# Rescheduled attention and feed-forward phases: wider PSUM rotation for transposed scores, earlier operand stacking and output projection, W1 low-part split moved to GpSimd

A Trainium2 kernel in raw Bass, reviewed for correctness before it was run.

## The reference

~~~python
import numpy as np
import jax
import jax.numpy as jnp
def _softmax(x, axis=-1):
    return jax.nn.softmax(x, axis=axis)
def _gelu(x):
    return jax.nn.gelu(x, approximate=True)
def _silu(x):
    return jax.nn.silu(x)
def _sigmoid(x):
    return jax.nn.sigmoid(x)
def _layernorm(x, axis=-1, eps=1e-05):
    m = jnp.mean(x, axis=axis, keepdims=True)
    v = jnp.var(x, axis=axis, keepdims=True)
    return (x - m) / jnp.sqrt(v + eps)
def _scatter_add(tgt, idx, src, axis=0):
    return tgt.at[idx].add(src)
def _segment_sum(src, seg, n):
    return jax.ops.segment_sum(src, seg, n)
kernel_name = 'mk_lm_tower_d1_tok_ids1024_r4_1a863f'
def setup_inputs(seed: int=0):
    np.random.seed(seed)
    _w = jnp.asarray
    def _rec_inputs():
        import jax
        import jax.numpy as jnp
        _rk = jax.random.key(seed)
        x = jax.random.randint(jax.random.fold_in(_rk, 1), (4, 512), 0, 256, jnp.int32)
        return x
    x = _rec_inputs()
    def _L0_tok_setup():
        import jax, jax.numpy as jnp
        import numpy as np
        B, T, V = (8, 512, 256)
        key = jax.random.key(seed)
        k1, k2, k3, k4, k5 = jax.random.split(key, 5)
        idx = jax.random.randint(k1, (B, T), 0, V)
        v = 0.02 * jax.random.normal(k2, (T, 1), dtype=jnp.float32)
        Wk = 0.02 * jax.random.normal(k3, (V, V), dtype=jnp.float32)
        Wq = 0.02 * jax.random.normal(k4, (V, V), dtype=jnp.float32)
        Wv = 0.02 * jax.random.normal(k5, (V, V), dtype=jnp.float32)
        return {'idx': idx, 'v': v, 'Wk': Wk, 'Wq': Wq, 'Wv': Wv}
    _L0_tok_all = _L0_tok_setup()
    _L0_tok_in = {k: v for k, v in _L0_tok_all.items() if k in ('v', 'Wk', 'Wq', 'Wv')}
    del _L0_tok_all
    def _L0_attn_setup():
        import jax, jax.numpy as jnp
        import numpy as np
        EMBED = 256
        HEADS = 16
        HEAD_DIM = EMBED // HEADS
        key = jax.random.key(seed)
        k1, k2, k3, k4, k5 = jax.random.split(key, 5)
        scale = 1.0 / np.sqrt(EMBED)
        return {'x': jax.random.normal(k1, (4, 512, EMBED), dtype=jnp.float32), 'qkv_w': jax.random.uniform(k2, (3 * EMBED, EMBED), minval=-scale, maxval=scale, dtype=jnp.float32), 'qkv_b': jax.random.uniform(k3, (3 * EMBED,), minval=-scale, maxval=scale, dtype=jnp.float32), 'out_w': jax.random.uniform(k4, (EMBED, EMBED), minval=-scale, maxval=scale, dtype=jnp.float32), 'out_b': jax.random.uniform(k5, (EMBED,), minval=-scale, maxval=scale, dtype=jnp.float32)}
    _L0_attn_all = _L0_attn_setup()
    _L0_attn_in = {k: v for k, v in _L0_attn_all.items() if k in ('qkv_w', 'qkv_b', 'out_w', 'out_b')}
    del _L0_attn_all
    def _L0_ffn_setup():
        import jax, jax.numpy as jnp
        import numpy as np
        LORA_DIM = 16
        LORA_TOKEN_INDEX = 1
        B, S, D, H = (4, 512, 256, 1024)
        key = jax.random.key(seed)
        ks = jax.random.split(key, 6)
        x = jax.random.normal(ks[0], (B, S, D), dtype=jnp.float32)
        W1 = jax.random.normal(ks[1], (H, D), dtype=jnp.float32) * 0.02
        b1 = jnp.zeros((H,), dtype=jnp.float32)
        W2 = jax.random.normal(ks[2], (D, H), dtype=jnp.float32) * 0.02
        b2 = jnp.zeros((D,), dtype=jnp.float32)
        scale = jnp.asarray(0.001, dtype=jnp.float32)
        return {'x': x, 'W1': W1, 'b1': b1, 'W2': W2, 'b2': b2, 'scale': scale}
    _L0_ffn_all = _L0_ffn_setup()
    _L0_ffn_in = {k: v for k, v in _L0_ffn_all.items() if k in ('W1', 'b1', 'W2', 'b2', 'scale')}
    del _L0_ffn_all
    return {'x': x, 'L0_tok_v': _L0_tok_in['v'], 'L0_tok_Wk': _L0_tok_in['Wk'], 'L0_tok_Wq': _L0_tok_in['Wq'], 'L0_tok_Wv': _L0_tok_in['Wv'], 'L0_attn_qkv_w': _L0_attn_in['qkv_w'], 'L0_attn_qkv_b': _L0_attn_in['qkv_b'], 'L0_attn_out_w': _L0_attn_in['out_w'], 'L0_attn_out_b': _L0_attn_in['out_b'], 'L0_ffn_W1': _L0_ffn_in['W1'], 'L0_ffn_b1': _L0_ffn_in['b1'], 'L0_ffn_W2': _L0_ffn_in['W2'], 'L0_ffn_b2': _L0_ffn_in['b2'], 'L0_ffn_scale': _L0_ffn_in['scale']}
def reference(x, L0_tok_v, L0_tok_Wk, L0_tok_Wq, L0_tok_Wv, L0_attn_qkv_w, L0_attn_qkv_b, L0_attn_out_w, L0_attn_out_b, L0_ffn_W1, L0_ffn_b1, L0_ffn_W2, L0_ffn_b2, L0_ffn_scale):
    import jax
    import jax.numpy as jnp
    def _L0_tok_ref(idx, v, Wk, Wq, Wv):
        import jax, jax.numpy as jnp
        import numpy as np
        B, T, V = (8, 512, 256)
        Tn = v.shape[0]
        Vn = Wk.shape[0]
        e = jax.nn.one_hot(idx, Vn, dtype=jnp.float32)
        pos = jnp.arange(Tn)
        rel = jnp.clip(pos[:, None] - pos[None, :], 0)
        pos_embd = jnp.tril(v[rel, 0])
        layer_one = jnp.einsum('ts,bsv->btv', pos_embd, e)
        K = layer_one @ Wk.T
        Q = e @ Wq.T
        attention = jnp.einsum('btv,bsv->bts', Q, K)
        causal = jnp.tril(jnp.ones((Tn, Tn), dtype=bool))
        masked_attention = jnp.where(causal, attention, 0.0)
        output = jnp.einsum('bts,bsv->btv', masked_attention, e @ Wv.T)
        logits = output + 0.001
        return logits
    def _L0_attn_ref(x, qkv_w, qkv_b, out_w, out_b):
        import jax, jax.numpy as jnp
        import numpy as np
        EMBED = 256
        HEADS = 16
        HEAD_DIM = EMBED // HEADS
        b, n, _ = x.shape
        qkv = (jnp.einsum('bne,fe->bnf', x, qkv_w) + qkv_b).reshape(b, n, 3, HEADS, HEAD_DIM)
        q, k, v = (qkv[:, :, 0], qkv[:, :, 1], qkv[:, :, 2])
        scores = jnp.einsum('bnhd,bmhd->bhnm', q, k) / jnp.sqrt(jnp.float32(HEAD_DIM))
        attn = jax.nn.softmax(scores, axis=-1)
        out = jnp.einsum('bhnm,bmhd->bnhd', attn, v).reshape(b, n, EMBED)
        return jnp.einsum('bne,fe->bnf', out, out_w) + out_b
    def _L0_ffn_ref(x, W1, b1, W2, b2, scale):
        import jax, jax.numpy as jnp
        import numpy as np
        LORA_DIM = 16
        LORA_TOKEN_INDEX = 1
        B, S, D, H = (4, 512, 256, 1024)
        Bx, Sx, Dx = x.shape
        Hx = W1.shape[0]
        lt = jax.lax.dynamic_slice_in_dim(x, LORA_TOKEN_INDEX, LORA_DIM, axis=1)
        even = lt[:, ::2, :]
        odd = lt[:, 1::2, :]
        m1 = (even[:, :4, :, None] * odd[:, :4, None, :]).reshape(Bx, Hx, Dx)
        m2 = (even[:, 4:, :, None] * odd[:, 4:, None, :]).reshape(Bx, Dx, Hx)
        h = jnp.einsum('bsd,hd->bsh', x, W1) + scale * jnp.einsum('bsd,bhd->bsh', x, m1) + b1
        h = jax.nn.gelu(h, approximate=False)
        out = jnp.einsum('bsh,oh->bso', h, W2) + scale * jnp.einsum('bsh,boh->bso', h, m2) + b2
        return out
    h = _L0_tok_ref(x, L0_tok_v, L0_tok_Wk, L0_tok_Wq, L0_tok_Wv)
    h = h + _L0_attn_ref(_layernorm(h, axis=-1), L0_attn_qkv_w, L0_attn_qkv_b, L0_attn_out_w, L0_attn_out_b)
    h = h + _L0_ffn_ref(_layernorm(h, axis=-1), L0_ffn_W1, L0_ffn_b1, L0_ffn_W2, L0_ffn_b2, L0_ffn_scale)
    return h
_drawn_inputs = setup_inputs
def setup_inputs(seed=0):
    import zlib
    import numpy as np
    out = dict(_drawn_inputs(seed))
    spreads = {'L0_ffn_b1': (0.0, 0.1), 'L0_ffn_b2': (0.0, 0.1)}
    factors = {}
    for name, (base, spread) in spreads.items():
        noise = np.random.default_rng([zlib.crc32(name.encode()), seed]).standard_normal(out[name].shape)
        drawn = base * np.exp(spread * noise) if base else spread * noise
        out[name] = jnp.asarray(drawn.astype(out[name].dtype))
    for name, factor in factors.items():
        out[name] = (out[name] * factor).astype(out[name].dtype)
    return out
~~~

## The kernel before

This version passed the check below.

Parts that the change does not touch are left out, as marked.

~~~python
from contextlib import ExitStack
from itertools import islice
import numpy as np
import concourse.bass as bass
from concourse import mybir
F32 = mybir.dt.float32
F32R = mybir.dt.float32r
I32 = mybir.dt.int32
ALU = mybir.AluOpType
ACT = mybir.ActivationFunctionType
AX = mybir.AxisListType
P = 128
B, T = 4, 512
D = 256
HID = 1024
HEADS, HD = 16, 16
NT = T // P
ND = D // P
NH = HID // P
GH = 4
NG = HEADS // GH
GR = GH * HD
VW = 32
MAXROW = 96
STK = MAXROW + 2
SLOTS = 3
LEAD = 24
EPS = 1e-5
PROBS = 4
RING = 3
def tower_kernel(nc, A):
    ctx = ExitStack()
    with ctx:
        def sb(name, shape, dt=F32):
            return ctx.enter_context(nc.sbuf_tensor(name, shape, dt))
        def sem(name):
            return ctx.enter_context(nc.semaphore(name))
        ident = sb("ident", [P, P])
        causal = sb("causal", [P, P])
        iota_free = sb("iota_free", [P, D])
# ... lines 41 to 78 left out
        hidT = [sb(f"hidT_{c}", [P, RING, T], F32R) for c in "hl"]
        def cut(pool, at, *shape):
            n = int(np.prod(shape))
            names = " ".join(f"d{i}" for i in range(len(shape)))
# ... lines 83 to 94 left out
        w1_full = probs[:, 0:2048].rearrange("p (j n) -> p j n", j=ND)
        w2_full = probs[:, 2048:4096].rearrange("p (k n) -> p k n", k=NH)
        gelu = probs[:, 4096:8192].rearrange("p (k n) -> p k n", k=NH)
        wstage = probs[:, :]
        def pb(name, shape):
            return ctx.enter_context(nc.psum_tensor(name, shape, F32))
        bank = [pb(f"bank{n}", [P, T])[:, :] for n in range(8)]
        QG, MIX, EV, ATT, TOK = (0, 1, 2, 3), (0, 1), (2, 3, 0, 1), (2, 3, 0, 1), (2, 3, 0, 1)
        TURN, QK, V = ((2, 3), (4, 5), (2, 3)), (0, 1, 6, 7), (2, 3)
        SUM, UP = (0, 1, 6, 7), (2, 3, 4, 5)
        def max_bank(n):
            return (4 if n < LEAD else 3) + n % 3
        idx_in = sem("idx_in")
        cols_in = sem("cols_in")
        small_loaded = sem("small_loaded")
        w_loaded = [sem(f"w_loaded{i}") for i in range(4)]
        consts = sem("consts")
        split_h, split_l = sem("split_h"), sem("split_l")
        g_made, g_split_h = sem("g_made"), sem("g_split_h")
        v_set, stacks_set = sem("v_set"), sem("stacks_set")
        idx_ready = sem("idx_ready")
        S = {n: sem(n) for n in (
            "onehot_made", "qg_sum", "mix_sum", "ev_sum", "qg_made", "mix_h", "mix_l", "ev_made",
            "att_sum", "att_masked", "att_h", "att_l", "tok_sum", "tok_made",
            "tok_eps", "tok_rstd", "tok_normed", "h_eps", "h_rstd", "h_normed", "turned", "xT_h", "xT_l", "odd_made",
# ... lines 120 to 129 left out
        def seq_waits(eng, b, ahead=0):
            def wait(name, k):
                eng.wait_ge(S[name], b * COUNT[name] + (ahead * COUNT[name] + k))
            return wait
        COUNT = dict(
            onehot_made=6, qg_sum=4, mix_sum=2, ev_sum=4, qg_made=4, mix_h=2, mix_l=2, ev_made=4,
# ... lines 136 to 145 left out
        SPLITS = [(toep, 0, T, 0), (wvT, T, ND * D, 0), (wqkvT, 1024, ND * 3 * D, 1), (woT, 2560, ND * D, 1)]
# ... lines 147 to 151 left out
        def _(sp):
            sp.dma_start(idx_row[:, :], A["idx"][0].partition_broadcast(P)).then_inc(idx_in, 16)
            sp.dma_start(idx_col_i[:, :], A["idx_cols"]).then_inc(cols_in, 16)
            sp.dma_start(wstage[:, 3072:3584].rearrange("p (k n) -> p k n", k=ND),
                         A["wq"].rearrange("(k p) n -> p k n", p=P)).then_inc(w_loaded[2], 16)
            sp.dma_start(wstage[:, 3584:4096].rearrange("p (k n) -> p k n", k=ND),
                         A["wk"].rearrange("(k p) n -> p k n", p=P)).then_inc(w_loaded[2], 16)
            sp.dma_start(wstage[:, 0:T], bass.AP(A["v_pad"].tensor, 0, [[1, P], [1, T]])).then_inc(w_loaded[0], 16)
            sp.dma_start(wstage[:, T:1024].rearrange("p (k n) -> p k n", k=ND),
                         A["wvT"].rearrange("(k p) n -> p k n", p=P)).then_inc(w_loaded[0], 16)
            sp.dma_start(wstage[:, 1024:2560].rearrange("p (k n) -> p k n", k=ND),
                         A["wqkvT"].rearrange("(k p) n -> p k n", p=P)).then_inc(w_loaded[1], 16)
            sp.dma_start(wstage[:, 2560:3072].rearrange("p (k n) -> p k n", k=ND),
                         A["woT"].rearrange("(k p) n -> p k n", p=P)).then_inc(w_loaded[1], 16)
            sp.dma_start(qk_bias[:, :], A["qk_bias"]).then_inc(small_loaded, 16)
            sp.dma_start(v_bias[:, :], A["v_bias"].partition_broadcast(P)).then_inc(small_loaded, 16)
            sp.dma_start(out_bias[:, :], A["out_bias"].partition_broadcast(P)).then_inc(small_loaded, 16)
            sp.dma_start(b1_col[:, :], A["b1_col"]).then_inc(small_loaded, 16)
            sp.dma_start(b2_row[:, :], A["b2"].partition_broadcast(P)).then_inc(small_loaded, 16)
            sp.dma_start(scale[:, :], A["scale"].partition_broadcast(P)).then_inc(small_loaded, 16)
            sp.sem_inc(h_free, 1)
            sp.wait_ge(S["onehot_made"], ND)
            sp.dma_start(idx_row[:, :], A["idx"][1].partition_broadcast(P)).then_inc(idx_in, 16)
            sp.wait_ge(stacks_set, 2)
            with sp.Fori(0, B) as b:
                wait = seq_waits(sp, b)
                def stack(g):
                    fb, at = g // 2, GR * (g % 2)
                    for dst, f, parts in ((k_stack, 2 + fb, (0, 1, 0)), (q_stack, fb, (0, 0, 1))):
                        for slot, part in enumerate(parts):
                            sp.dma_start(f32(dst[HD * slot:HD * (slot + 1), g % SLOTS, :]),
                                         f32(qk[part][at:at + GR, f, :])).then_inc(stack_in[g], 16)
                def stack_max(g):
                    wait("max_h", g + 1)
                    wait("max_l", g + 1)
                    for part in range(2):
                        sp.dma_start(f32(q_stack[MAXROW + part:MAXROW + part + 1, g % SLOTS, :]),
                                     f32(neg_max[part][:, g % 2, :])).then_inc(max_in[g], 16)
                seq_waits(sp, b, 1)("onehot_made", ND)
                sp.dma_start(idx_row[:, :], A["idx"][b + 2].partition_broadcast(P)).then_inc(idx_in, 16)
                wait("qk_h", 2)
                wait("qk_l", 2)
                stack(0)
                stack(1)
                wait("qk_h", 4)
                wait("qk_l", 4)
                stack(2)
                stack_max(0)
                stack_max(1)
                wait("scoresT", GH * NT)
                stack(3)
                stack_max(2)
                stack_max(3)
                wait("pv_done", NG * NT - PROBS + 1)
                sp.dma_start(w1_full, A["w1T"]).then_inc(w1_in, 16)
                wait("pv_done", NG * NT - PROBS + 2)
                sp.dma_start(w2_full, A["w2T"]).then_inc(w2_in, 16)
                for i in range(NT):
                    wait("out_made", i + 1)
                    sp.dma_start(A["out"][b, P * i:P * (i + 1), :], h[:, i, :]).then_inc(h_free, 16)
            sp.wait_ge(h_free, 64 * B + 1)
        @block.gpsimd
        def _(pool):
            pool.memset(ident[:, :], 0.0).then_inc(consts, 1)
            pool.memset(causal[:, :], 1.0).then_inc(consts, 1)
            pool.memset(minus_half[:, :], -0.5).then_inc(consts, 1)
            pool.iota(iota_free[:, :], [[1, D]], base=0, channel_multiplier=0,
                      allow_small_or_imprecise_dtypes=True).then_inc(consts, 1)
            pool.iota(row_id[:, :], [[P, ND]], base=0, channel_multiplier=1,
                      allow_small_or_imprecise_dtypes=True).then_inc(consts, 1)
            pool.wait_ge(consts, 5)
            pool.affine_select(out=ident[:, :], in_=ident[:, :], compare_op=ALU.not_equal, fill=1.0,
                               base=0, pattern=[[-1, P]], channel_multiplier=1).then_inc(consts, 1)
            pool.affine_select(out=causal[:, :], in_=causal[:, :], compare_op=ALU.is_ge, fill=0.0,
                               base=0, pattern=[[1, P]], channel_multiplier=-1).then_inc(consts, 1)
            for n, (dst, at, width, load) in enumerate(SPLITS):
                pool.wait_ge(w_loaded[load], 32)
                pool.tensor_scalar(flat(dst[0]), wstage[:, at:at + width], 1.0, 0.0, ALU.mult, ALU.add)\
                    .then_inc(split_h, 1)
            pool.memset(v_ext[:, :, :, HD:VW], 0.0).then_inc(v_set, 1)
            pool.wait_ge(v_set, 1)
            pool.memset(v_ext[:, :, :, HD:HD + 1], 1.0).then_inc(v_set, 1)
            pool.memset(f32(q_stack[0:MAXROW, :, :]), 0.0).then_inc(stacks_set, 1)
            pool.memset(f32(k_stack[0:STK, :, :]), 1.0).then_inc(stacks_set, 1)
            pool.wait_ge(small_loaded, 16 * 6)
            def inverse_std(wait, norm):
                wait(f"{norm}_eps", 1)
                pool.tensor_tensor(rstd[:, :], var_eps[:, :], minus_half[:, :], ALU.pow)\
                    .then_inc(S[f"{norm}_rstd"], 1)
            inverse_std(seq_waits(pool, 0), "tok")
            with pool.Fori(0, B) as b:
                wait = seq_waits(pool, b)
                pool.wait_ge(h_free, b * 64 + 1)
                for i in range(NT):
                    wait("tok_made", i + 1)
                    pool.tensor_tensor(h[:, i, :], tok[:, i, :], out_bias[:, :], ALU.add)\
                        .then_inc(S["bias_added"], 1)
                inverse_std(seq_waits(pool, b, 1), "tok")
                inverse_std(wait, "h")
                wait("h_normed", NT)
                for i in range(NT):
                    pool.tensor_tensor(h[:, i, :], h[:, i, :], b2_row[:, :], ALU.add)\
                        .then_inc(S["b2_added"], 1)
        @block.scalar
        def _(act):
            for j in range(ND):
                act.wait_ge(g_made, j + 1)
                act.activation(g_mat[0][:, j, :], bank[j][:, 0:D], ACT.Copy).then_inc(g_split_h, 1)
            def tok_operands_high(wait):
                for j in range(ND):
                    for part in range(2):
                        wait("qg_sum", 2 * j + part + 1)
                        act.activation(qgT[part][:, j, :], bank[QG[2 * j + part]], ACT.Copy).then_inc(S["qg_made"], 1)
                for j in range(ND):
                    wait("mix_sum", j + 1)
                    act.activation(mixT[0][:, j, :], bank[MIX[j]], ACT.Copy).then_inc(S["mix_h"], 1)
                for i in range(NT):
                    wait("ev_sum", i + 1)
                    act.activation(ev[:, i, :, :], bank[EV[i]], ACT.Copy).then_inc(S["ev_made"], 1)
                for k in range(NT):
                    wait("att_masked", k + 1)
                    act.activation(att[0][:, tri[k]:tri[k] + T - P * k], bank[ATT[k]][:, P * k:T], ACT.Copy)\
                        .then_inc(S["att_h"], 1)
            def tok_out(wait, i):
                wait("tok_sum", i + 1)
                act.activation(tok[:, i, :], bank[TOK[i]][:, 0:D], ACT.Copy, bias=0.001)\
                    .then_inc(S["tok_made"], 1)
            def turned_high(wait, n, j):
                wait("turned", ND * n + j + 1)
                act.activation(xT[0][:, j, :], bank[TURN[n][j]], ACT.Copy).then_inc(S["xT_h"], 1)
            first = seq_waits(act, 0)
            tok_operands_high(first)
            for i in range(NT):
                tok_out(first, i)
            for j in range(ND):
                turned_high(first, 0, j)
            act.wait_ge(small_loaded, 16 * 6)
            with act.Fori(0, B) as b:
                wait, wait_next = seq_waits(act, b), seq_waits(act, b, 1)
                for n, f in enumerate((2, 0, 3, 1)):
                    wait("qk_sum", n + 1)
                    act.activation(qk[0][:, f, :], bank[QK[n]], ACT.Identity, bias=qk_bias[:, f:f + 1])\
                        .then_inc(S["qk_h"], 1)
                def max_high(g):
                    wait("max_turned", g + 1)
                    act.activation(neg_max[0][:, g % 2, :], bank[7][0:GH * NT, 0:P], ACT.Copy, scale=-1.0)\
                        .then_inc(S["max_h"], 1)
                tok_operands_high(wait_next)
                wait("bias_added", NT)
                tok_out(wait_next, 0)
                max_high(0)
                for i in range(1, NT):
                    tok_out(wait_next, i)
                for s in range(NG * NT):
                    g, kb = s // NT, s % NT
                    for i in range(GH):
                        n = GH * s + i
                        wait("scoresT", n + 1)
                        if s >= PROBS and i == 0:
                            wait("pv_done", s - PROBS + 1)
                        act.activation(probs_ring[:, s % PROBS, i, :], bank[n % 3], ACT.Exp,
                                       scale=float(HD) ** -0.5).then_inc(S["exped"], 1)
                        if i == 1 and kb == 2 and g + 1 < NG:
                            max_high(g + 1)
                        if i == 1 and kb == 1 and g >= 1:
                            wait("pv_done", NT * g)
                            act.activation(attT[:, :], bank[6], ACT.Copy).then_inc(S["attT_made"], 1)
                    if s == 12:
                        turned_high(wait, 1, 0)
                act.activation(table_switch[:, 0:1], minus_half[:, 0:1], ACT.Gelu)
                wait("pv_done", NT * NG)
                act.activation(attT[:, :], bank[6], ACT.Copy).then_inc(S["attT_made"], 1)
                turned_high(wait, 1, 1)
                for j in range(ND):
                    turned_high(wait, 2, j)
                for i in range(4):
                    wait("w1_made", i + 1)
                    cols = slice(D * i, D * (i + 1))
                    act.activation(w1_now[0][:, :, cols], w1_full[:, :, cols], ACT.Copy).then_inc(S["w1_h"], 1)
                def w2_high(j):
                    wait("w2_made", j + 1)
                    act.activation(w2_now[0][:, j::ND, :], w2_full[:, j::ND, :], ACT.Copy).then_inc(S["w2_h"], 1)
                def hidden_high(k):
                    if k >= RING:
                        wait("hid_used", k - RING + 1)
                    act.wait_ge(S["gelu_made"], b * NH + k + 1)
                    act.activation(hidT[0][:, k % RING, :], gelu[:, k, :], ACT.Copy).then_inc(S["hid_h"], 1)
                for k in range(NH):
                    wait("hid_sum", k + 1)
# ... lines 341 to 351 left out
        def _(dve):
# ... lines 353 to 406 left out
            def turned_low(wait, n, j):
                wait("xT_h", ND * n + j + 1)
                dve.tensor_tensor(xT[1][:, j, :], bank[TURN[n][j]], f32(xT[0][:, j, :]),
                                  ALU.subtract).then_inc(S["xT_l"], 1)
            def values(wait, i):
                wait("v_sum", i // 2 + 1)
                dve.tensor_tensor(
                    v_ext[:, i, :, 0:HD],
                    bank[V[i // 2]][:, D * (i % 2):D * (i % 2 + 1)].rearrange("p (h d) -> p h d", d=HD),
                    v_bias[:, :].rearrange("p (h d) -> p h d", d=HD), ALU.add).then_inc(S["v_made"], 1)
            first = seq_waits(dve, 0)
            for j in range(ND):
# ... lines 419 to 439 left out
            with dve.Fori(0, B) as b:
                wait, wait_next = seq_waits(dve, b), seq_waits(dve, b, 1)
                for n, f in enumerate((2, 0, 3, 1)):
                    wait("qk_h", n + 1)
                    dve.scalar_tensor_tensor(out=qk[1][:, f, :], in0=bank[QK[n]],
                                             scalar=qk_bias[:, f:f + 1], in1=f32(qk[0][:, f, :]),
                                             op0=ALU.add, op1=ALU.subtract).then_inc(S["qk_l"], 1)
                def max_of(n):
                    g = n // (GH * NT)
                    at = n % (GH * NT)
                    wait("scores", n + 1)
                    dve.reduce_max(row_max[:, g % 2, at:at + 1], bank[max_bank(n)], axis=AX.X)\
                        .then_inc(S["reduced"], 1)
                def max_low(g):
                    wait("max_h", g + 1)
                    dve.scalar_tensor_tensor(out=neg_max[1][:, g % 2, :], in0=bank[7][0:GH * NT, 0:P], scalar=-1.0,
                                             in1=f32(neg_max[0][:, g % 2, :]), op0=ALU.mult, op1=ALU.subtract)\
                        .then_inc(S["max_l"], 1)
                def normalise(g):
                    wait("att_turned", g + 1)
                    o = bank[7].rearrange("p (n h w) -> p n h w", n=NT, h=GH)
                    dve.reciprocal(inv_sum[:, :, :], o[:, :, :, HD]).then_inc(S["recip"], 1)
                    wait("recip", g + 1)
                    dve.tensor_tensor(
                        xn[:, :, GR * g:GR * (g + 1)].rearrange("p n (h d) -> p n h d", h=GH), o[:, :, :, 0:HD],
                        inv_sum[:, :, :].unsqueeze(3).broadcast_to([P, NT, GH, HD]), ALU.mult)\
                        .then_inc(S["att_out"], 1)
                def w1_low(i):
                    wait("w1_h", i + 1)
                    cols = slice(D * i, D * (i + 1))
                    dve.tensor_tensor(w1_now[1][:, :, cols], w1_full[:, :, cols], f32(w1_now[0][:, :, cols]),
                                      ALU.subtract).then_inc(S["w1_l"], 1)
                MG = GH * NT
                for j in range(ND):
                    max_of(j)
                    mix_low(wait_next, j)
                for n in range(2, 6):
                    max_of(n)
                for k in range(NT):
                    att_mask(wait_next, k)
                    max_of(6 + 2 * k)
                    if k:
                        att_low(wait_next, k - 1)
                    max_of(7 + 2 * k)
                att_low(wait_next, NT - 1)
                for n in range(14, NG * MG):
                    max_of(n)
                    if n % MG == 2 and n > MG:
                        max_low(n // MG - 1)
                    if n == 3 * MG:
                        normalise(0)
                normalise(1)
                max_low(NG - 1)
                turned_low(wait, 1, 0)
                for i in range(NT):
                    row_stats(wait_next, tok, "tok_made", i)
                variance("tok")
                normalise(2)
                apply_norm(wait_next, tok_n, tok, "tok")
                normalise(3)
                turned_low(wait, 1, 1)
                for i in range(NT):
                    wait("bias_added", i + 1)
                    wait("proj_sum", i + 1)
                    dve.tensor_tensor(h[:, i, :], bank[i][:, 0:D], h[:, i, :], ALU.add).then_inc(S["resid"], 1)
                    if i:
# ... lines 506 to 512 left out
                    dve.tensor_scalar(odd_scaled[:, j, :], bank[2 + j][:, 2:18:2], scale[:, 0:1], None, ALU.mult)\
                        .then_inc(S["odd_made"], 1)
                wait("odd_made", ND)
                dve.wait_ge(w1_in, b * 16 + 16)
                for i in range(4):
                    wait("bcast", i // 2 + 1)
                    for j in range(ND):
                        last = dve.scalar_tensor_tensor(
                            out=w1_full[:, j, D * i:D * (i + 1)], in0=bank[6 + i // 2][:, D * (i % 2):D * (i % 2 + 1)],
                            scalar=odd_scaled[:, j, i:i + 1], in1=w1_full[:, j, D * i:D * (i + 1)],
                            op0=ALU.mult, op1=ALU.add)
                    last.then_inc(S["w1_made"], 1)
                    if i:
                        w1_low(i - 1)
                w1_low(3)
                def w2_fold(j):
                    for i in range(4):
                        wait("bcast", 2 + i // 2 + 1)
                        last = dve.scalar_tensor_tensor(
                            out=w2_full[:, j::ND, 64 * i:64 * (i + 1)],
                            in0=bank[i // 2][:, D * (i % 2):D * (i % 2 + 1)].rearrange("p (q r) -> p r q", r=4),
                            scalar=odd_scaled[:, j, 4 + i:5 + i], in1=w2_full[:, j::ND, 64 * i:64 * (i + 1)],
                            op0=ALU.mult, op1=ALU.add)
                    last.then_inc(S["w2_made"], 1)
                def w2_low(j):
                    wait("w2_h", j + 1)
                    dve.tensor_tensor(w2_now[1][:, j::ND, :], w2_full[:, j::ND, :], f32(w2_now[0][:, j::ND, :]),
                                      ALU.subtract).then_inc(S["w2_l"], 1)
                dve.wait_ge(w2_in, b * 16 + 16)
                w2_fold(0)
# ... lines 543 to 545 left out
                for k in range(NH):
# ... lines 547 to 553 left out
                    dve.tensor_tensor(hidT[1][:, k % RING, :], gelu[:, k, :], f32(hidT[0][:, k % RING, :]),
                                      ALU.subtract).then_inc(S["hid_l"], 1)
                for j in range(ND):
                    turned_low(wait_next, 0, j)
# ... lines 558 to 565 left out
        def _(pe):
            def split_product(out, lhs, rhs, inner):
                passes = [(k, a, c) for k in range(inner) for a, c in ((0, 0), (0, 1), (1, 0))]
                for n, (k, a, c) in enumerate(passes):
# ... lines 570 to 572 left out
            wk = wstage[:, 3584:4096].rearrange("p (k n) -> p k n", k=ND)
            pe.wait_ge(w_loaded[2], 32)
            for j in range(ND):
                for k in range(ND):
                    last = pe.matmul(bank[j][:, 0:D], wq[:, k, P * j:P * (j + 1)], wk[:, k, :],
                                     start=(k == 0), stop=(k == ND - 1))
                last.then_inc(g_made, 1)
            def qg_product(j, part):
                for k in range(ND):
                    last = pe.matmul(bank[QG[2 * j + part]], g_mat[part][:, k, P * j:P * (j + 1)],
                                     onehotT[:, k, :], start=(k == 0), stop=(k == ND - 1))
                last.then_inc(S["qg_sum"], 1)
            def mix_product(wait, j):
                wait("qg_made", j + 1)
# ... lines 587 to 592 left out
            def ev_product(wait, i):
# ... lines 594 to 597 left out
                for part in range(2):
                    for k in range(ND):
                        last = pe.matmul(bank[EV[i]][:, D * part:D * (part + 1)],
                                         onehotT[:, k, P * i:P * (i + 1)], wvT[part][:, k, :],
                                         start=(k == 0), stop=(k == ND - 1))
                last.then_inc(S["ev_sum"], 1)
            def att_product(wait, k):
                wait("ev_made", k + 1)
                wait("mix_l", ND)
                split_product(bank[ATT[k]][:, P * k:T], lambda a, j: mixT[a][:, j, P * k:P * (k + 1)],
                              lambda c, j: qgT[c][:, j, P * k:T], ND).then_inc(S["att_sum"], 1)
            def tok_product(wait, i):
                wait("att_h", i + 1)
                wait("att_l", i + 1)
                split_product(bank[TOK[i]][:, 0:D],
                              lambda a, k: att[a][:, tri[k] + P * (i - k):tri[k] + P * (i - k + 1)],
                              lambda c, k: ev[:, k, c, :], i + 1).then_inc(S["tok_sum"], 1)
            pe.wait_ge(split_l, ND + 2)
            pe.wait_ge(consts, 7)
            first = seq_waits(pe, 0)
            first("onehot_made", 6)
            for j in range(ND):
# ... lines 620 to 629 left out
            def turn(n, src, j, wait_block=None):
                for i in range(NT):
                    if wait_block:
                        wait_block(i)
                    last = pe.transpose(bank[TURN[n][j]][:, P * i:P * (i + 1)],
                                        src[:, i, P * j:P * (j + 1)], ident[:, :])
                last.then_inc(S["turned"], 1)
            def value_products(wait):
                wait("xT_h", ND)
                wait("xT_l", ND)
                for i in range(NT):
                    last = split_product(bank[V[i // 2]][:, D * (i % 2):D * (i % 2 + 1)],
                                         lambda a, k: xT[a][:, k, P * i:P * (i + 1)],
                                         lambda c, k: wqkvT[c][:, k, 2 * D:3 * D], ND)
                    if i % 2:
                        last.then_inc(S["v_sum"], 1)
            first("tok_normed", NT)
            for j in range(ND):
                turn(0, tok_n, j)
            pe.wait_ge(split_l, ND + len(SPLITS))
            pe.wait_ge(v_set, 2)
            value_products(first)
            with pe.Fori(0, B) as b:
                wait, wait_next = seq_waits(pe, b), seq_waits(pe, b, 1)
                for n, f in enumerate((2, 0, 3, 1)):
                    split_product(bank[QK[n]], lambda a, k: wqkvT[a][:, k, P * f:P * (f + 1)],
                                  lambda c, k: xT[c][:, k, :], ND).then_inc(S["qk_sum"], 1)
                def scores_for_max(n):
                    g, hd, i = n // (GH * NT), n // NT % GH, n % NT
                    if n == 2:
                        wait("qk_l", 3)
                    elif n >= 3:
                        wait("reduced", n - 2 if n < LEAD else n - 1)
                    if n % (GH * NT) == 0:
                        pe.wait_ge(stack_in[g], b * 96 + 96)
                    at = T * hd
                    pe.matmul(bank[max_bank(n)], q_stack[0:80, g % SLOTS, at + P * i:at + P * (i + 1)],
                              k_stack[0:80, g % SLOTS, at:at + T], start=True, stop=True).then_inc(S["scores"], 1)
                def turn_max(g):
                    wait("reduced", GH * NT * (g + 1))
                    if g == 0:
                        wait("qk_h", 4)
                        wait("qk_l", 4)
                    elif g == 1:
                        wait("max_l", 1)
                    else:
                        wait("att_out", g - 1)
                    pe.transpose(bank[7][0:GH * NT, 0:P], row_max[:, g % 2, :], ident[:, :])\
                        .then_inc(S["max_turned"], 1)
                def scoresT_block(s, i):
                    g, kb, n = s // NT, s % NT, GH * s + i
                    if kb == 0 and i == 0:
                        pe.wait_ge(max_in[g], b * 32 + 32)
                    if n == 0:
                        wait_next("tok_made", NT)
                    elif n >= 3:
                        wait("exped", n - 2)
                    pe.matmul(bank[n % 3], k_stack[0:STK, g % SLOTS, T * i + P * kb:T * i + P * (kb + 1)],
                              q_stack[0:STK, g % SLOTS, T * i:T * (i + 1)], start=True, stop=True)\
                        .then_inc(S["scoresT"], 1)
                def weigh_values(s):
                    g, kb = s // NT, s % NT
                    if s == 0:
                        wait("reduced", LEAD)
                    wait("exped", GH * (s + 1))
                    if kb == 0 and g >= 1:
                        wait("attT_made", g)
                    for i in range(GH):
                        last = pe.matmul(bank[6][VW * i:VW * (i + 1), :], v_ext[:, kb, GH * g + i, :],
                                         probs_ring[:, s % PROBS, i, :], start=(kb == 0), stop=(kb == NT - 1))
                    last.then_inc(S["pv_done"], 1)
                def turn_out(g):
                    wait("attT_made", g + 1)
# ... lines 703 to 706 left out
                    for i in range(NT):
                        last = pe.transpose(bank[7][:, P * i:P * (i + 1)], attT[:, P * i:P * (i + 1)], ident[:, :])
                    last.then_inc(S["att_turned"], 1)
                MG = GH * NT
                left = iter(range(NG * MG))
                def more_scores(count):
                    for n in islice(left, count):
                        scores_for_max(n)
                wait_next("onehot_made", 6)
                wait("qk_l", 2)
                wait("v_made", NT)
                for j in range(ND):
                    for part in range(2):
                        qg_product(j, part)
                for j in range(ND):
                    mix_product(wait_next, j)
                    more_scores(1)
                for i in range(NT):
                    ev_product(wait_next, i)
                    more_scores(1)
                for k in range(NT):
                    att_product(wait_next, k)
                    more_scores(2)
                tok_product(wait_next, 0)
                more_scores(4)
                turn_max(0)
                for i in range(1, NT):
                    tok_product(wait_next, i)
                    more_scores(2)
                for s in range(NG * NT):
                    g, kb = s // NT, s % NT
                    for i in range(GH):
                        scoresT_block(s, i)
                        more_scores(1)
                        if i == 1 and kb == 2 and g + 1 < NG:
                            turn_max(g + 1)
                    if kb == 1 and g >= 1:
                        turn_out(g - 1)
                    if s:
                        weigh_values(s - 1)
                    if s == 12:
                        wait("att_out", 2)
                        wait("reduced", NG * MG)
                        turn(1, xn, 0)
                weigh_values(NG * NT - 1)
                turn_out(NG - 1)
                wait("att_out", NG)
                turn(1, xn, 1)
                wait("xT_h", 2 * ND)
                wait("xT_l", 2 * ND)
                for i in range(NT):
                    split_product(bank[i][:, 0:D], lambda a, k: xT[a][:, k, P * i:P * (i + 1)],
                                  lambda c, k: woT[c][:, k, :], ND).then_inc(S["proj_sum"], 1)
                turn(2, xn, 0, lambda i: wait("h_normed", i + 1))
                turn(2, xn, 1)
                for n, to in enumerate((6, 7, 0, 1)):
                    for i in range(2):
                        token = 2 * (2 * n + i) + 1
                        last = pe.matmul(bank[to][:, D * i:D * (i + 1)], ident[:, token:token + 1].broadcast_to([P, P]), xn[:, 0, :],
                                         start=True, stop=True)
                    last.then_inc(S["bcast"], 1)
                wait("xT_h", 3 * ND)
                wait("xT_l", 3 * ND)
                wait("odd_made", ND)
                def up(k):
                    if k % 2 == 0:
                        wait("w1_h", k // 2 + 1)
                        wait("w1_l", k // 2 + 1)
                    if k >= 4:
                        wait("gelu_made", k - 3)
                    split_product(bank[UP[k % 4]], lambda a, j: w1_now[a][:, j, P * k:P * (k + 1)],
                                  lambda c, j: xT[c][:, j, :], ND).then_inc(S["hid_sum"], 1)
                AHEAD = 4
                for k in range(AHEAD):
                    up(k)
                for k in range(NH):
# ... lines 783 to 787 left out
                    for i in range(NT):
                        for n, (a, c) in enumerate(((0, 0), (0, 1), (1, 0))):
                            last = pe.matmul(bank[SUM[i]][:, 0:D],
                                             hidT[a][:, k % RING, P * i:P * (i + 1)], w2_now[c][:, k, :],
                                             start=(k == 0 and n == 0), stop=(k == NH - 1 and n == 2))
                    last.then_inc(S["hid_used"], 1)
                    if k + AHEAD < NH:
                        up(k + AHEAD)
# ... lines 796 to 818 left out
def kernel(**inputs):
# ... lines 820 to 826 left out
    for name, a in laid.items():
        a = np.ascontiguousarray(a)
        arrays[f"in_{name}_dram"] = a
        A[name] = nc.dram_tensor(f"in_{name}_dram", a.shape, mybir.dt.from_np(a.dtype), kind="ExternalInput").ap()
    A["out"] = nc.dram_tensor("out_dram", (B, T, D), F32, kind="ExternalOutput").ap()
# ... lines 832 to 835 left out
~~~

## The change

The change shortens stalls in the per-sequence loop without altering the arithmetic. Once all maximum scores are reduced, the transposed scores rotate over five PSUM banks instead of three. The first half of the output projection runs before the last attention group is turned, and the first group's key rows are stacked as soon as their projection is ready. The low part of the W1 split moves from the Vector engine to GpSimd, and the maximum, normalise and turn steps are re-timed to match.

~~~diff
--- before.py
+++ after.py
@@ -24,8 +24,9 @@
 MAXROW = 96
 STK = MAXROW + 2
 SLOTS = 3
 LEAD = 24
+WIDE = 44
 EPS = 1e-5
 PROBS = 4
 RING = 3
 def tower_kernel(nc, A):
@@ -103,8 +104,10 @@
         TURN, QK, V = ((2, 3), (4, 5), (2, 3)), (0, 1, 6, 7), (2, 3)
         SUM, UP = (0, 1, 6, 7), (2, 3, 4, 5)
         def max_bank(n):
             return (4 if n < LEAD else 3) + n % 3
+        def scoresT_bank(n):
+            return n % 3 if n < WIDE else (2, 0, 1, 3, 5)[(n - WIDE) % 5]
         idx_in = sem("idx_in")
         cols_in = sem("cols_in")
         small_loaded = sem("small_loaded")
         w_loaded = [sem(f"w_loaded{i}") for i in range(4)]
@@ -174,33 +177,41 @@
             sp.dma_start(idx_row[:, :], A["idx"][1].partition_broadcast(P)).then_inc(idx_in, 16)
             sp.wait_ge(stacks_set, 2)
             with sp.Fori(0, B) as b:
                 wait = seq_waits(sp, b)
-                def stack(g):
-                    fb, at = g // 2, GR * (g % 2)
-                    for dst, f, parts in ((k_stack, 2 + fb, (0, 1, 0)), (q_stack, fb, (0, 0, 1))):
-                        for slot, part in enumerate(parts):
-                            sp.dma_start(f32(dst[HD * slot:HD * (slot + 1), g % SLOTS, :]),
-                                         f32(qk[part][at:at + GR, f, :])).then_inc(stack_in[g], 16)
+                def k_rows(g):
+                    for slot, part in enumerate((0, 1, 0)):
+                        sp.dma_start(f32(k_stack[HD * slot:HD * (slot + 1), g % SLOTS, :]),
+                                     f32(qk[part][GR * (g % 2):GR * (g % 2 + 1), 2 + g // 2, :])).then_inc(stack_in[g], 16)
+                def q_rows(g):
+                    for slot, part in enumerate((0, 0, 1)):
+                        sp.dma_start(f32(q_stack[HD * slot:HD * (slot + 1), g % SLOTS, :]),
+                                     f32(qk[part][GR * (g % 2):GR * (g % 2 + 1), g // 2, :])).then_inc(stack_in[g], 16)
                 def stack_max(g):
                     wait("max_h", g + 1)
                     wait("max_l", g + 1)
                     for part in range(2):
                         sp.dma_start(f32(q_stack[MAXROW + part:MAXROW + part + 1, g % SLOTS, :]),
                                      f32(neg_max[part][:, g % 2, :])).then_inc(max_in[g], 16)
                 seq_waits(sp, b, 1)("onehot_made", ND)
                 sp.dma_start(idx_row[:, :], A["idx"][b + 2].partition_broadcast(P)).then_inc(idx_in, 16)
+                wait("qk_h", 1)
+                wait("qk_l", 1)
+                k_rows(0)
                 wait("qk_h", 2)
                 wait("qk_l", 2)
-                stack(0)
-                stack(1)
+                q_rows(0)
+                k_rows(1)
+                q_rows(1)
                 wait("qk_h", 4)
                 wait("qk_l", 4)
-                stack(2)
+                k_rows(2)
+                q_rows(2)
                 stack_max(0)
                 stack_max(1)
                 wait("scoresT", GH * NT)
-                stack(3)
+                k_rows(3)
+                q_rows(3)
                 stack_max(2)
                 stack_max(3)
                 wait("pv_done", NG * NT - PROBS + 1)
                 sp.dma_start(w1_full, A["w1T"]).then_inc(w1_in, 16)
@@ -247,8 +258,13 @@
                     pool.tensor_tensor(h[:, i, :], tok[:, i, :], out_bias[:, :], ALU.add)\
                         .then_inc(S["bias_added"], 1)
                 inverse_std(seq_waits(pool, b, 1), "tok")
                 inverse_std(wait, "h")
+                for i in range(4):
+                    wait("w1_h", i + 1)
+                    cols = slice(D * i, D * (i + 1))
+                    pool.tensor_tensor(w1_now[1][:, :, cols], w1_full[:, :, cols], f32(w1_now[0][:, :, cols]),
+                                       ALU.subtract).then_inc(S["w1_l"], 1)
                 wait("h_normed", NT)
                 for i in range(NT):
                     pool.tensor_tensor(h[:, i, :], h[:, i, :], b2_row[:, :], ALU.add)\
                         .then_inc(S["b2_added"], 1)
@@ -297,20 +313,20 @@
                     act.activation(neg_max[0][:, g % 2, :], bank[7][0:GH * NT, 0:P], ACT.Copy, scale=-1.0)\
                         .then_inc(S["max_h"], 1)
                 tok_operands_high(wait_next)
                 wait("bias_added", NT)
-                tok_out(wait_next, 0)
-                max_high(0)
-                for i in range(1, NT):
+                for i in range(NT):
+                    if i == 2:
+                        max_high(0)
                     tok_out(wait_next, i)
                 for s in range(NG * NT):
                     g, kb = s // NT, s % NT
                     for i in range(GH):
                         n = GH * s + i
                         wait("scoresT", n + 1)
                         if s >= PROBS and i == 0:
                             wait("pv_done", s - PROBS + 1)
-                        act.activation(probs_ring[:, s % PROBS, i, :], bank[n % 3], ACT.Exp,
+                        act.activation(probs_ring[:, s % PROBS, i, :], bank[scoresT_bank(n)], ACT.Exp,
                                        scale=float(HD) ** -0.5).then_inc(S["exped"], 1)
                         if i == 1 and kb == 2 and g + 1 < NG:
                             max_high(g + 1)
                         if i == 1 and kb == 1 and g >= 1:
@@ -463,13 +479,8 @@
                     dve.tensor_tensor(
                         xn[:, :, GR * g:GR * (g + 1)].rearrange("p n (h d) -> p n h d", h=GH), o[:, :, :, 0:HD],
                         inv_sum[:, :, :].unsqueeze(3).broadcast_to([P, NT, GH, HD]), ALU.mult)\
                         .then_inc(S["att_out"], 1)
-                def w1_low(i):
-                    wait("w1_h", i + 1)
-                    cols = slice(D * i, D * (i + 1))
-                    dve.tensor_tensor(w1_now[1][:, :, cols], w1_full[:, :, cols], f32(w1_now[0][:, :, cols]),
-                                      ALU.subtract).then_inc(S["w1_l"], 1)
                 MG = GH * NT
                 for j in range(ND):
                     max_of(j)
                     mix_low(wait_next, j)
@@ -483,11 +494,11 @@
                     max_of(7 + 2 * k)
                 att_low(wait_next, NT - 1)
                 for n in range(14, NG * MG):
                     max_of(n)
-                    if n % MG == 2 and n > MG:
+                    if n % MG == 3 and n > MG:
                         max_low(n // MG - 1)
-                    if n == 3 * MG:
+                    if n == 3 * MG - 1:
                         normalise(0)
                 normalise(1)
                 max_low(NG - 1)
                 turned_low(wait, 1, 0)
@@ -521,11 +532,8 @@
                             out=w1_full[:, j, D * i:D * (i + 1)], in0=bank[6 + i // 2][:, D * (i % 2):D * (i % 2 + 1)],
                             scalar=odd_scaled[:, j, i:i + 1], in1=w1_full[:, j, D * i:D * (i + 1)],
                             op0=ALU.mult, op1=ALU.add)
                     last.then_inc(S["w1_made"], 1)
-                    if i:
-                        w1_low(i - 1)
-                w1_low(3)
                 def w2_fold(j):
                     for i in range(4):
                         wait("bcast", 2 + i // 2 + 1)
                         last = dve.scalar_tensor_tensor(
@@ -658,9 +666,9 @@
                     g, hd, i = n // (GH * NT), n // NT % GH, n % NT
                     if n == 2:
                         wait("qk_l", 3)
                     elif n >= 3:
-                        wait("reduced", n - 2 if n < LEAD else n - 1)
+                        wait("reduced", n - 2)
                     if n % (GH * NT) == 0:
                         pe.wait_ge(stack_in[g], b * 96 + 96)
                     at = T * hd
                     pe.matmul(bank[max_bank(n)], q_stack[0:80, g % SLOTS, at + P * i:at + P * (i + 1)],
@@ -682,10 +690,12 @@
                         pe.wait_ge(max_in[g], b * 32 + 32)
                     if n == 0:
                         wait_next("tok_made", NT)
                     elif n >= 3:
-                        wait("exped", n - 2)
-                    pe.matmul(bank[n % 3], k_stack[0:STK, g % SLOTS, T * i + P * kb:T * i + P * (kb + 1)],
+                        wait("exped", n - 2 if n < WIDE + 3 else n - 4)
+                    if n == WIDE:
+                        wait("reduced", NG * MG)
+                    pe.matmul(bank[scoresT_bank(n)], k_stack[0:STK, g % SLOTS, T * i + P * kb:T * i + P * (kb + 1)],
                               q_stack[0:STK, g % SLOTS, T * i:T * (i + 1)], start=True, stop=True)\
                         .then_inc(S["scoresT"], 1)
                 def weigh_values(s):
                     g, kb = s // NT, s % NT
@@ -726,14 +736,13 @@
                     more_scores(1)
                 for k in range(NT):
                     att_product(wait_next, k)
                     more_scores(2)
-                tok_product(wait_next, 0)
-                more_scores(4)
-                turn_max(0)
-                for i in range(1, NT):
+                for i in range(NT):
+                    if i == 2:
+                        turn_max(0)
                     tok_product(wait_next, i)
-                    more_scores(2)
+                    more_scores(2 if i < 2 else 3)
                 for s in range(NG * NT):
                     g, kb = s // NT, s % NT
                     for i in range(GH):
                         scoresT_block(s, i)
@@ -745,19 +754,26 @@
                     if s:
                         weigh_values(s - 1)
                     if s == 12:
                         wait("att_out", 2)
-                        wait("reduced", NG * MG)
                         turn(1, xn, 0)
                 weigh_values(NG * NT - 1)
+                def project(k, i):
+                    for n, (a, c) in enumerate(((0, 0), (0, 1), (1, 0))):
+                        last = pe.matmul(bank[i][:, 0:D], xT[a][:, k, P * i:P * (i + 1)], woT[c][:, k, :],
+                                         start=(k == 0 and n == 0), stop=(k == ND - 1 and n == 2))
+                    return last
+                wait("xT_h", ND + 1)
+                wait("xT_l", ND + 1)
+                for i in range(NT):
+                    project(0, i)
                 turn_out(NG - 1)
                 wait("att_out", NG)
                 turn(1, xn, 1)
                 wait("xT_h", 2 * ND)
                 wait("xT_l", 2 * ND)
                 for i in range(NT):
-                    split_product(bank[i][:, 0:D], lambda a, k: xT[a][:, k, P * i:P * (i + 1)],
-                                  lambda c, k: woT[c][:, k, :], ND).then_inc(S["proj_sum"], 1)
+                    project(1, i).then_inc(S["proj_sum"], 1)
                 turn(2, xn, 0, lambda i: wait("h_normed", i + 1))
                 turn(2, xn, 1)
                 for n, to in enumerate((6, 7, 0, 1)):
                     for i in range(2):
~~~

## The check

The check is the build for the chip, then a run in the instruction-level simulator with its race detector on. The run must end, and the outputs must be finite and agree with the reference within bounds. The ways it can end:

A. it passes
B. a data race: two accesses to the same memory (SBUF, PSUM or DRAM) that nothing orders, a PSUM bank conflict among them
C. a semaphore race: a wait that different increments can meet, or an increment or clear that is not ordered with a wait and can change what the wait sees
D. deadlock or hang: instructions wait on each other for ever, whether the build finds the cycle, the simulator stops, or the run times out
E. NaN or inf turns up in an output or on the way
F. wrong values: finite, but they differ from the reference by more than the check allows
G. a read of memory that was never written or still holds another tile's data, or an access out of bounds
H. the build refuses the kernel: no space, an operand or instruction that the hardware rules do not allow, or a check of the builder such as low-precision accumulation
I. the chip stops the program with an error

## The review, before the run

**Transposed-score banks.** PE writes `bank[scoresT_bank(n)]` and ACT reads it in the Exp.
- n=41, 42, 43 use banks 2, 0, 1. n=44, 45, 46 use 2, 0, 1 and wait `exped` 42, 43, 44, which is exactly the previous user of each bank.
- n=47 takes bank 3 and n=48 takes bank 5. Both were maximum-score banks, and `if n == WIDE: wait("reduced", NG * MG)` has already drained them.
- From n=49 the period is five and the wait is n-4, so score n-5 has been read. For n=49, `exped` 45 covers n=44 in bank 2.
- That wait can be met. 24 maximum scores are issued before the loop (2+4+8+2+2+3+3) and one per block after, so score 63 goes out after n=39.

**Banks 4 and 5 for `turn(1, …)`.** The `reduced` wait removed at s=12 is covered by the one at n=44 (s=11). Bank 4 is not in the new rotation. Bank 5 is rewritten only after `weigh_values(15)`, which waits for `exped` 64.

**Maximum scores.** `wait("reduced", n - 2)` for n>=24 gives indices up to n-3, and the rotation is three banks.
- At the seam, n=25 (bank 4) follows n=21 and n=26 (bank 5) follows n=22.
- n=24 (bank 3) follows `tok_made` NT, taken in scoresT block 0.
- Bank 6 is still guarded by `wait("reduced", LEAD)`.

**Deadlock around the moved steps.**
- `turn_max(0)` needs `reduced` 16, and scores 0..17 are already issued. ACT takes `max_high(0)` after `tok_out` 0 and 1, whose products precede the turn on PE.
- `max_low(0)` follows `max_of(19)`. Score 19 needs only `reduced` 17. Score 23 needs index 20, after `max_low(0)`, and by then the turn has been issued.
- `max_low(1)` follows index 35, issued after block 11. `turn_max(1)` is at block 9.
- `normalise(0)` follows index 47, the last score before `turn_out(0)` at s=5. Score 47 waits only for `reduced` 45. `turn_max(2)` at s=6 then gets `att_out` 1.
- `max_low(2)` follows index 51, after `turn_max(2)` at block 25.

**Split projection.** `project(0, i)` opens groups in banks 0..3 and `project(1, i)` closes them.
- In between, PE writes only bank 7 (`turn_out`) and bank 5 (`turn`), so no start clears the open groups. The Trainium skill's PSUM page limits that clear to the bank written.
- All Exp reads of banks 0..3 ended with `exped` 64.
- Operand half 0 is ready at `xT_h`/`xT_l` ND+1 = 3. DVE issues that `turned_low` before `normalise(2)`, so waiting ahead of `turn_out(3)` closes no cycle.
- Pass order and sums are unchanged.

**Stacking.** The QK order is f = 2, 0, 3, 1. `k_rows(0)` reads f=2 after count 1; `q_rows(0)` reads f=0 after count 2. There are still six DMAs, 96 per group. Slot 0 was last read by the previous trip's group 3, which precedes this trip's `qk_sum` on PE.

**W1 low part on GpSimd.** `w1_full` and `w1_now` are SBUF, so no PSUM access arises.
- `wait("w1_h", i + 1)` follows ACT, which follows DVE's `w1_made`, so the folded columns and the high part are complete. DVE folds other columns meanwhile.
- `w1_l` still counts 4 per trip, from one engine. PE waits for it in `up(k)`.
- The next writers of `w1_full` (Exp in slot 0, then the W1 load) come after PE work that already waited for `w1_l`.
- GpSimd finishes `inverse_std(wait, "h")` first, so the path to `w1_h` is not blocked. The b2 addition is only delayed.
- An F32R destination written by GpSimd already exists in the `SPLITS` loop.

**Least trusted place.** `w1_now` is defined in omitted lines and may share memory through `cut`. GpSimd's first write follows DVE's first fold and PE's first broadcast, as the old DVE write did. Later reuse must already follow PE's `up` reads, which follow `w1_l`. The omitted waits of `turn_out` on bank 7 are the other unseen spot; waits on `max_l` g+2, or `att_out` for the last group, fit the new order.

Chances: A 88%, B 5%, C 1%, D 3%, E 0.5%, F 1%, G 0.5%, H 1%, I 0%.

Forecast: A

## The result

The version passed the check.

## Which parts matter

Each of these was run through the same check:

- the change without its part at lines 178 to 202 (from `def stack(g):`) of the kernel before: passed the check
- the change without its part at lines 730 to 759 (from `tok_product(wait_next, 0)`) of the kernel before: passed the check

## Why

The changed kernel passed, and the printed lines give an ordering for the places below, apart from those named under Not settled. No failing variant was run, so each slip named below is not run.

**Five-bank rotation.** Blocks n=41, 42, 43 use banks 2, 0, 1. Blocks 44, 45, 46 use 2, 0, 1 again. `wait("exped", n - 2 if n < WIDE + 3 else n - 4)` asks there for 42, 43, 44, which means the Exps of 41, 42, 43 are done. Block 47 opens bank 3 and block 48 opens bank 5. Block 49 returns to bank 2 and waits for `exped` 45, so block 44 has been read.

The tuple starts with 2 because 44 % 3 is 2. Had it started with 0, block 44 would take bank 0, last filled by block 42, while its wait covers only block 41. Using n - 4 from block 44 on would let block 44 overwrite block 41's bank with only block 43's wait for `exped` 41 behind it, which covers block 40.

**Banks 3 and 5 changing hands.** The pre-loop issues 24 maximum scores and each block adds one, so the last goes out after block 39. `turn_max(3)` sits in block 41 and waits for `reduced` GH * NT * 4 = 64. PE therefore knows banks 3 to 5 are drained before `if n == WIDE` repeats that wait, and before `turn(1, xn, 0)` takes bank 4 at s=12. After the last transposed score, bank 5 is next written by `turn(1, xn, 1)`, after `weigh_values(NG * NT - 1)` has waited for `exped` 64.

**Looser wait for maximum scores.** `wait("reduced", n - 2)` covers index n - 3. From n=27 that is exactly the bank's previous user; at the seam, n=25 and n=26 follow 21 and 22. Allowing n - 3 from n=27 on would lose the order.

**Re-timed steps.** PE issues scores 0 to 17, then `turn_max(0)`, which needs `reduced` 16. `max_low(0)` follows `max_of(19)`, and score 19 needs only `reduced` 17. `normalise(0)` follows `max_of(47)`; score 47 goes out after block 23, and `turn_out(0)` follows in the same s=5. `turn_max(2)` in block 25 then gets its `att_out`.

The run without the part at lines 730 to 759 combined the old PE order, with the projection in one piece and the s=12 wait back, with the new ACT and DVE orders and passed. The new ACT and DVE orders thus do not depend on the new PE order.

**Split projection.** `project(0, i)` opens one accumulation in each of banks 0 to 3. Until `project(1, i)` closes them, PE writes only banks 7 and 5, so no start touches an open sum. `wait("xT_l", ND + 1)` is met by DVE's `turned_low(wait, 1, 0)`, which stands before `normalise(2)` and needs nothing from the later `turn_out(NG - 1)`. Waiting for 2 * ND at that point would have deadlocked: PE would wait for a half that it turns only further down.

**Key rows.** The projection order is f = 2, 0, 3, 1. `k_rows(0)` reads f=2 after count 1 and `q_rows(0)` reads f=0 after count 2. Six DMAs still make 96. The run without the part at lines 178 to 202 also passed, so the earlier start is not needed for correctness.

**W1 low part on GpSimd.** Each slice waits for `w1_h`, which follows ACT's copy, which follows DVE's `w1_made`. DVE meanwhile folds other columns. `w1_full` lies in `probs`, apparently in probability slot 0, since its load waits for `pv_done` 13; the next trip's Exp there waits for `scoresT`, and PE issues that only after `up` has waited for `w1_l`.

**Not settled.** The bank rotation and the GpSimd move were not left out one at a time. `w1_now`'s placement and some waits in `turn_out` stand in omitted lines; only the passing runs speak for them.

## On a chip

No run on a chip is shown. The Trainium skill's SBUF page says that a Vector instruction with two SBUF inputs and a GpSimd instruction that reads SBUF contend, the one that starts second waiting for the first, so the moved W1 subtraction may change timing there. Nothing shown measures whether the change is faster.

## The review in hindsight

The forecast was right. The deciding step was counting the bank seam: "n=44, 45, 46 use 2, 0, 1 and wait `exped` 42, 43, 44, which is exactly the previous user of each bank." Placing the turns and normalisations by block number answered the deadlock question for the printed waits, and the new ACT and DVE orders also passed with the old PE order.

One step was correct but incomplete. The review says the `reduced` wait removed at s=12 "is covered by the one at n=44". The cover comes earlier: `turn_max(3)` in block 41 runs `wait("reduced", GH * NT * (g + 1))` with g=3, which is 64. The explicit wait at block 44 is therefore redundant, and so was the removed one. This does not affect the forecast.

## What to carry to other kernels

When a buffer rotation changes length in mid-stream, list the bank and the awaited count for every index around the seam and for the first full turn of the new rotation; at each index the awaited count must cover the bank's previous user, so check the start of the new sequence against the phase of the old one. When a wait is removed, look for the earlier wait on the same in-order engine that already implies it. When an accumulation is split around other work, check that nothing issued in between starts a matmul in the same bank or otherwise writes it, and that its operands need nothing issued later, since the skill's PSUM page says a start clears the written-bits of the bank in the quadrants it writes.
